# A change to a kernel

A Trainium2 kernel in raw Bass. Each change is traced through the code before it is run; then its result is given, and at the end why.

## The inputs

From the reference program:

~~~python
kernel_name = 'mk_seq_preln_d4_jaxref_r4_9a56f0'
~~~

The reference program's inputs, by name, type and shape:

~~~text
L0_attn_x: float32 [4, 512, 512]
L0_attn_Wq: float32 [512, 512]
L0_attn_Wk: float32 [512, 128]
L0_attn_Wv: float32 [512, 128]
L0_attn_Wo: float32 [512, 512]
L0_ffn_gate_w: float32 [1408, 512]
L0_ffn_up_w: float32 [1408, 512]
L0_ffn_down_w: float32 [512, 1408]
L0_ffn_gate_s: float32 [1408]
L0_ffn_up_s: float32 [1408]
L0_ffn_down_s: float32 [512]
L1_attn_ln_g: float32 [512]
L1_attn_ln_b: float32 [512]
L1_attn_Wq: float32 [512, 512]
L1_attn_bq: float32 [512]
L1_attn_Wk: float32 [512, 512]
L1_attn_bk: float32 [512]
L1_attn_Wv: float32 [512, 512]
L1_attn_bv: float32 [512]
L1_attn_Wo: float32 [512, 512]
L1_attn_bo: float32 [512]
L1_ffn_w_router: float32 [512]
L1_ffn_wq: float32 [512, 2048]
L1_ffn_bq: float32 [2048]
L1_ffn_wk: float32 [512, 1024]
L1_ffn_bk: float32 [1024]
L1_ffn_wv: float32 [512, 1024]
L1_ffn_bv: float32 [1024]
L1_ffn_wo: float32 [2048, 512]
L1_ffn_w_gate: float32 [512, 2048]
L1_ffn_w_up: float32 [512, 2048]
L1_ffn_w_down: float32 [2048, 512]
L1_ffn_ln1_w: float32 [512]
L1_ffn_ln2_w: float32 [512]
L2_attn_q_w: float32 [512, 512]
L2_attn_q_b: float32 [512]
L2_attn_kv_w: float32 [1024, 512]
L2_attn_kv_b: float32 [1024]
L2_attn_o_w: float32 [512, 512]
L2_ffn_w_fc: float32 [2048, 512]
L2_ffn_w_proj: float32 [512, 2048]
L3_attn_wq_comp: float32 [512, 128]
L3_attn_wq_up: float32 [128, 2048]
L3_attn_wk: float32 [512, 128]
L3_attn_wv: float32 [512, 128]
L3_attn_q_norm_w: float32 [128]
L3_attn_k_norm_w: float32 [128]
L3_attn_sink_logit: float32 [16]
L3_attn_out_w1: float32 [4, 512, 512]
L3_attn_out_w2: float32 [2048, 512]
L3_ffn_lut: float32 [16]
L3_ffn_gate_idx: int32 [1376, 512]
L3_ffn_up_idx: int32 [1376, 512]
L3_ffn_down_idx: int32 [512, 1376]
~~~

## The kernel

This version passes the check below. Parts that the changes do not touch are left out, as marked.

~~~python
import numpy as np
import concourse.bass as bass
from concourse import mybir
from contextlib import ExitStack
F32 = mybir.dt.float32
F32R = mybir.dt.float32r
BF16 = mybir.dt.bfloat16
I32 = mybir.dt.int32
ACT = mybir.ActivationFunctionType
ALU = mybir.AluOpType
AX = mybir.AxisListType
P = 128
D = 512
DC = D // P
NB = 4
T = 512
TT = T // P
NT = NB * TT
# ... lines 19 to 27 stand in the diff
    def __call__(self, b, u):
        return self.sem, (b * self.per + (self.base + u) if self.per else self.base + u)
    def advance(self, n):
        self.base += n
# ... lines 32 to 35 left out
        for key, bank in jobs:
# ... lines 37 to 41 left out
    def bank(self, key):
        return self.where[key][0]
# ... lines 44 to 52 left out
    def fills(self, key):
        return self.full_c[self.where[key][0]].sem
# ... lines 55 to 69 left out
class Program:
    CONST_BYTES = 2624
    def __init__(self, nc, ins, out, ctx):
        self.nc, self.ins, self.out = nc, ins, out
        self.ctx = ctx
        self.ps = [ctx.enter_context(nc.psum_tensor(f"bank{k}", [P, 512], F32)) for k in range(8)]
        self.full = [Count(self.sem(f"bank_full{k}")) for k in range(8)]
        self.free = [Count(self.sem(f"bank_free{k}"), 1) for k in range(8)]
# ... lines 78 to 80 left out
        self.at = self.base
# ... lines 82 to 84 left out
        self.ident_b = self.sb("ident_b", [P, P], BF16)
        self.mask_b = self.sb("mask_b", [P, 2, P], BF16)
# ... lines 87 to 92 left out
        assert self.at - top <= self.CONST_BYTES, self.at - top
# ... lines 94 to 103 stand in the diff
        self.table_out = [Count(self.sem(f"table_out{i}")) for i in range(2)]
    def still(self, engine):
        engine.sem_inc(self.held[engine.engine], 1)
    def sem(self, name):
        return self.ctx.enter_context(self.nc.semaphore(name))
    def count(self, name, per=0, start=0):
        if name not in self.counts:
            self.counts[name] = Count(self.sem(name), start)
# ... lines 112 to 121 left out
    def sb(self, name, shape, dt, offset=None):
        size = int(np.prod(shape[1:])) * (2 if dt == BF16 else 4)
        size = (size + 31) // 32 * 32
        if offset is None:
            offset = self.at
            self.at += size
        assert offset + size <= SBUF_END, (name, offset + size)
        return self.nc.alloc_sbuf_tensor_at(name, shape, dt, offset=offset)
    def pair(self, name, shape):
        hi = self.sb(name + "_hi", shape, F32R)
        at = self.at
# ... lines 133 to 145 left out
    def norm_vector(self, dve, J, b, xn, clip=None):
# ... lines 147 to 203 left out
    def norm_lo_vector(self, dve, J, b, xT):
        c_hi = self.counts["xT_hi"]
        for tt in range(TT):
# ... lines 207 to 209 left out
            dve.tensor_tensor(xT[1][:, :, tt * P:(tt + 1) * P], bank[:, :].rearrange("p (c n) -> p c n", c=DC),
                              xT[0][:, :, tt * P:(tt + 1) * P].bitcast(F32), ALU.subtract).then_inc(J.frees(key), 1)
# ... lines 212 to 215 left out
def table_part(array, i):
    part = array[i // 2 // 3][i // 2 % 3]
    return part[:, i % 2 * TABLE_COLS:(i % 2 + 1) * TABLE_COLS]
def table_moves(prog, sp, first, last):
    def fetch(i):
        if i >= last:
# ... lines 222 to 234 stand in the diff
def table_steps(prog, pool, start, end):
    for n in range(start, end):
        i, s = n // TABLE_STEPS, n % TABLE_STEPS
        idx, total = prog.table_idx[i % 2], prog.table_sum[i % 2]
        if s == 0:
            pool.wait_ge(*prog.table_in[i % 2](0, 16 * (i // 2 + 1)))
            if i >= 2:
                pool.wait_ge(*prog.table_out[i % 2](0, 16 * (i // 2)))
            pool.tensor_scalar(total[:, :], idx[:, :], 0.0, prog.table_lut[:, 0:1], ALU.is_equal, ALU.mult).then_inc(prog.table_step.sem, 1)
        elif s == 1 or s % 2 == 0 and s < TABLE_STEPS - 1:
# ... lines 245 to 247 left out
            pool.tensor_scalar(prog.table_term[k % 3][:, :], idx[:, :], float(k), prog.table_lut[:, k:k + 1], ALU.is_equal,
                               ALU.mult).then_inc(prog.table_step.sem, 1)
        else:
# ... lines 251 to 256 stand in the diff
    def begin(self, pool, stage):
        pool.wait_ge(*self.prog.table_lut_in(0, 16 * stage))
    def run(self, pool):
        a, total = self.first * TABLE_STEPS, (self.last - self.first) * TABLE_STEPS
        table_steps(self.prog, pool, a + self.n * total // self.calls, a + (self.n + 1) * total // self.calls)
        self.n += 1
def split_weights(prog, act, dve, pieces, which):
    hi_done, lo_done = prog.counts["w_hi"], prog.counts["w_lo"]
    for i, (arrived, hi, lo, raw) in enumerate(pieces):
        if which == "hi":
            act.wait_ge(*arrived)
            act.activation(hi, raw, ACT.Copy).then_inc(hi_done.sem, 1)
        else:
            dve.wait_ge(*hi_done(0, i + 1))
            dve.tensor_tensor(lo, raw, hi.bitcast(F32), ALU.subtract).then_inc(lo_done.sem, 1)
def attention32(prog, name, kv_chunks, biased, share):
    nc, ins, ps, x = prog.nc, prog.ins, prog.ps, prog.x
    KC = kv_chunks
    HD = 32
    G = P // HD
    scale = HD ** -0.5
    split_y = KC == 1
    prog.at = prog.stage_at
# ... lines 280 to 290 left out
    Q, _ = prog.pair(name + "_Q", [P, DC, T])
    K, _ = prog.pair(name + "_K", [P, KC, T])
    V = prog.sb(name + "_V", [P, TT, KC * P], F32)
    WIDTH = (512, 512, 256)
# ... lines 295 to 301 stand in the diff
    rec = prog.sb(name + "_rec", [P, P], F32)
    sums = prog.sb(name + "_sums", [P, TT, HD], F32)
    spread = prog.sb(name + "_spread", [P, TT, P], F32)
    if biased:
        aff = prog.sb(name + "_aff", [P, 4, DC], F32)
        bv = prog.sb(name + "_bv", [P, DC], F32)
        wide = prog.sb(name + "_wide", [P, DC, P], F32, offset=at_pt)
        bo = prog.sb(name + "_bo", [P, D], F32)
    S_PARTS = [[(0, 3)], [(0, 2), (384, 0)], [(0, 1)]]
    T_PARTS = [[(0, 0)], [(0, 1), (384, 3)], [(0, 2)]]
# ... lines 312 to 314 left out
    ORDER = [("T", 0, c) for c in range(DC)] + [("qkv", 0, i) for i in range(len(QKV))]
# ... lines 316 to 342 left out
    for kind, at, k in ORDER:
# ... lines 344 to 347 left out
        elif kind in ("max", "exp"):
# ... lines 349 to 358 left out
    J = Jobs(prog.full, prog.free, jobs)
    full, vacant, read = (lambda key: J.full(key, 0)), (lambda key: J.vacant(key, 0)), (lambda key: J.read(key, 0))
# ... lines 361 to 363 left out
    c_const, c_init = prog.count("const_in"), prog.count("init")
    c_stat, c_mv, c_var, c_rstd = (prog.count(n) for n in ("stats", "mv", "var", "rstd"))
    c_xn, c_shift, c_rec = (prog.count(n) for n in ("xn", "shift", "rec"))
# ... lines 367 to 373 stand in the diff
        return at[0] * DC + at[1]
    def pv_done(at, j):
        return full(("sum", at)) if j == 2 else c_pv(0, 2 * unit(at) + j + 1)
    with nc.Block() as block:
        @block.sync
        def _(sp):
            for i, (w, n) in enumerate(((wq_raw, "Wq"), (wk_raw, "Wk"), (wv_raw, "Wv"), (wo_raw, "Wo"))):
# ... lines 381 to 386 stand in the diff
                            sp.dma_start(aff[:, i_, :], ins[f"{name}_{n_}"]).then_inc(c_const.sem, 16)
                        sp.dma_start(bv[:, :], ins[f"{name}_bv"]).then_inc(c_const.sem, 16)
            if biased:
                sp.dma_start(bo[:, :], ins[f"{name}_bo"].partition_broadcast(P)).then_inc(w_in[3].sem, 16)
            table_moves(prog, sp, *share)
        @block.gpsimd
        def _(pool):
# ... lines 394 to 415 left out
            table = TableShare(prog, share, len([1 for e in ORDER if e[0] == "exp"]))
# ... lines 417 to 440 left out
        def _(act):
# ... lines 442 to 448 left out
            for kind, at, k in ORDER:
# ... lines 450 to 461 left out
                elif kind == "qkv":
# ... lines 463 to 467 left out
                    to = (Q if what == "Q" else K)[0][:, c, :]
                    if biased:
                        col = 2 if what == "Q" else 3
# ... lines 471 to 495 left out
        def _(dve):
# ... lines 497 to 504 left out
            def normalise(b):
# ... lines 506 to 509 left out
                for tt in range(TT):
                    t = b * TT + tt
                    dve.tensor_scalar(xn[tt][:, :], x[:, t * D:(t + 1) * D], prog.mv[:, t, 0:1], prog.rstd[:, t:t + 1],
                                      ALU.subtract, ALU.mult).then_inc(c_xn.sem, 1)
            statistics(0)
            normalise(0)
            for kind, at, k in ORDER:
                if kind == "T":
# ... lines 518 to 520 left out
                    dve.tensor_tensor(xT[1][:, k, :], xT_raw[:, k, :], xT[0][:, k, :].bitcast(F32), ALU.subtract).then_inc(c_xlo.sem, 1)
                    if n == DC - 1:
                        for i, (w, raw, _) in enumerate(WEIGHTS):
                            dve.wait_ge(*c_whi(0, i + 1))
                            dve.tensor_tensor(w[1][:, :, :], raw[:, :, :], w[0][:, :, :].bitcast(F32), ALU.subtract).then_inc(c_wlo.sem, 1)
                        if biased:
                            dve.wait_ge(*c_const(0, 16 * n_const))
# ... lines 528 to 530 left out
                elif kind == "qkv" and QKV[k][0] != "V":
# ... lines 532 to 535 left out
                    if biased:
                        col = 2 if what == "Q" else 3
                        last = dve.scalar_tensor_tensor(pair[1][:, c, :], ps[J.bank(key)][:, :], aff[:, col, c:c + 1], pair[0][:, c, :].bitcast(F32),
                                                        ALU.add, ALU.subtract)
                    else:
# ... lines 541 to 546 stand in the diff
                        dve.wait_ge(*read("const"))
                        dve.sem_inc(c_init.sem, 1)
                    for f in range(3 * k, 3 * k + 3):
                        j, g = FILLS[f]
                        key = ("max", at, f)
                        dve.wait_ge(*full(key))
# ... lines 553 to 560 stand in the diff
                    hi = L[:, :, :].rearrange("p t (g r) -> p t g r", g=G)
                    for f in range(9, 12):
                        dve.wait_ge(*read(("max", at, f)))
                    if n:
                        before = n - 1
# ... lines 566 to 574 stand in the diff
                        normalise(at[0] + 1)
# ... lines 576 to 598 left out
        def _(pe):
            for kind, at, k in ORDER:
# ... lines 601 to 630 left out
                elif kind in ("max", "exp"):
# ... lines 632 to 635 left out
                    if kind == "exp" and k == 0:
                        pe.wait_ge(*read(("rows", at)))
                        if unit(at) == 0:
                            pe.wait_ge(*c_init(0, n_init))
                            pe.wait_ge(*c_const(0, 16 * n_const))
# ... lines 641 to 643 left out
                    for n in range(2):
                        for step in range(4 if kind == "exp" else 3):
                            for f in some:
                                j, g = FILLS[f]
                                parts = (S_PARTS if kind == "max" else T_PARTS)[j]
                                if n >= len(parts):
                                    continue
                                col, t = parts[n]
                                strip = slice(HD * g, HD * (g + 1))
                                out = ps[J.bank((kind, at, f))]
                                if step == 3:
                                    wide_ = (TT - t) * P
                                    pe.matmul(out[:, col:col + wide_], ones_r[HD * g:HD * g + 2, :], mrow[HD * g:HD * g + 2, t * P:T],
                                              start=False, stop=False, skip_group_check=True)
                                    continue
# ... lines 659 to 666 stand in the diff
                                              start=n == 0 and step == 0, stop=False, skip_group_check=True)
# ... lines 668 to 682 stand in the diff
                    pe.wait_ge(*vacant(key))
                    for qt in range(TT):
                        last = pe.transpose(ps[J.bank(key)][:, qt * P:(qt + 1) * P], L[:, qt, :].bitcast(F32), prog.ident[:, :])
                    last.then_inc(J.fills(key), 1)
                elif kind == "pv":
# ... lines 688 to 695 left out
                    for f in range(4 * k, 4 * k + 4):
                        pe.wait_ge(*read(("exp", at, f)))
                    for col, kt in T_PARTS[k]:
                        for g in range(G):
                            strip = slice(HD * g, HD * (g + 1))
# ... lines 701 to 705 left out
                    for col, kt in T_PARTS[k]:
                        for qt in range(kt, TT):
                            for g in range(G):
                                strip = slice(HD * g, HD * (g + 1))
# ... lines 710 to 713 left out
                elif kind == "bc":
                    key = (kind, at)
                    pe.wait_ge(*read(("sum", at)))
                    for qt in range(TT):
                        last = pe.matmul(ps[J.bank(key)][:, qt * P:(qt + 1) * P], spread[:, qt, :], rec[:, :], start=qt == 0, stop=qt == TT - 1,
                                         skip_group_check=True)
# ... lines 720 to 760 left out
    nc, ins, x = prog.nc, prog.ins, prog.x
# ... lines 762 to 778 left out
def feed_forward(prog, name, inter, scaled, store, share):
    nc, ins, ps, x = prog.nc, prog.ins, prog.ps, prog.x
    NJ = (inter + P - 1) // P
    width = [min(P, inter - j * P) for j in range(NJ)]
    prog.at = prog.stage_at
    at = prog.at
    W, W_raw = prog.pair(name + "_w", [P, NJ * 3 * D])
    early = prog.at
    xT, _ = prog.pair(name + "_xT", [P, DC, T])
# ... lines 788 to 798 left out
    c_const = prog.count("const_in")
    weights = ins[f"{name}_w"] if share else prog.table_w
    n_const = 3 if scaled else 0
# ... lines 802 to 811 left out
    J = Jobs(prog.full, prog.free, jobs)
    full, vacant, read = (lambda *key: J.full(key, 0)), (lambda *key: J.vacant(key, 0)), (lambda *key: J.read(key, 0))
# ... lines 814 to 817 left out
    def used(i):
        b, j = i // NJ, i % NJ
        return full("Y", b, TT - 1) if j == NJ - 1 else c_used(0, i - b + 1)
    with nc.Block() as block:
        @block.sync
        def _(sp):
            if scaled:
                sp.dma_start(gate_s[:, :], ins[f"{name}_gate_s"]).then_inc(c_const.sem, 16)
# ... lines 826 to 838 stand in the diff
                        t = b * TT + tt
# ... lines 840 to 843 left out
        def _(pool):
            def roots(b):
                r = slice(b * TT, (b + 1) * TT)
                pool.wait_ge(*c_mv(0, b + 1))
                pool.tensor_scalar(prog.var[:, 0, r], prog.mv[:, r, 1], 1e-5, None, ALU.add).then_inc(c_var.sem, 1)
# ... lines 849 to 857 stand in the diff
                    pool.wait_ge(*read("U", b, j))
# ... lines 859 to 862 left out
                    pool.tensor_tensor(h[i % 2][1][0:n, :], sg[i % 2][0:n, :], h[i % 2][0][0:n, :].bitcast(F32),
# ... lines 864 to 871 stand in the diff
                if j < NJ:
                    act.wait_ge(*w_in[j](0, 16))
                    act.activation(W[0][:, j * 3 * D:(j + 1) * 3 * D], W_raw[:, j * 3 * D:(j + 1) * 3 * D], ACT.Copy).then_inc(c_whi.sem, 1)
            def turned(b):
                for i, tt in enumerate(range(TT)):
# ... lines 877 to 880 left out
            for j in range(AHEAD):
# ... lines 882 to 887 stand in the diff
                    act.wait_ge(*full("G", b, j))
                    if i >= 2:
                        act.wait_ge(*c_lo(0, i - 1))
                    act.activation(sg[i % 2][0:n, :], ps[J.bank(("G", b, j))][0:n, :], ACT.Silu,
# ... lines 892 to 897 stand in the diff
        def _(dve):
# ... lines 899 to 906 left out
            def normalise(b, which):
                dve.wait_ge(*c_rstd(0, b + 1))
                for tt in which:
# ... lines 910 to 916 left out
                    dve.tensor_scalar(xn[tt % NX][:, :], x[:, t * D:(t + 1) * D], prog.mv[:, t, 0:1], prog.rstd[:, t:t + 1],
                                      ALU.subtract, ALU.mult).then_inc(c_xn.sem, 1)
            def rest(b):
                for tt in range(TT):
                    dve.wait_ge(*c_xhi(0, b * TT + tt + 1))
                    dve.tensor_tensor(xT[1][:, :, tt * P:(tt + 1) * P], ps[J.bank(("T", b, tt))][:, :].rearrange("p (c n) -> p c n", c=DC),
                                      xT[0][:, :, tt * P:(tt + 1) * P].bitcast(F32), ALU.subtract).then_inc(J.frees(("T", b, tt)), 1)
            def weight(j):
                if j < NJ:
                    dve.wait_ge(*c_whi(0, j + 1))
                    dve.tensor_tensor(W[1][:, j * 3 * D:(j + 1) * 3 * D], W_raw[:, j * 3 * D:(j + 1) * 3 * D],
                                      W[0][:, j * 3 * D:(j + 1) * 3 * D].bitcast(F32), ALU.subtract).then_inc(c_wlo.sem, 1)
            statistics(0)
            normalise(0, range(TT))
# ... lines 931 to 936 stand in the diff
                for j in range(NJ):
                    n = width[j]
                    dve.wait_ge(*full("U", b, j))
                    dve.wait_ge(*read("G", b, j))
                    up = ps[J.bank(("U", b, j))][0:n, :]
                    s = sg[(b * NJ + j) % 2][0:n, :]
# ... lines 943 to 945 left out
                        last = dve.tensor_tensor(s, up, s, ALU.mult)
# ... lines 947 to 952 stand in the diff
                        normalise(b + 1, range(NX))
# ... lines 954 to 1029 left out
def attention512(prog, name, share):
    nc, ins, ps, x = prog.nc, prog.ins, prog.ps, prog.x
    scale = 128 ** -0.5
    H = P // 2
    prog.at = prog.stage_at
# ... lines 1035 to 1039 left out
    xT, _ = prog.pair(name + "_xT", [P, DC, T])
    xn = [prog.sb(f"{name}_xn{i}", [P, D], F32) for i in range(TT)]
    at_u = prog.at
    U, _ = prog.pair(name + "_U", [P, TT, D])
    at_pt = prog.at
    PT, _ = prog.pair(name + "_PT", [P, TT, T])
    after = prog.at
    for n, at in (("v", at_pt), ("o", at_u)):
        prog.at = at
        w[n], raw[n] = prog.pair(f"{name}_w{n}", [P, DC, D])
    prog.at = after
# ... lines 1051 to 1058 left out
    bias = prog.sb(name + "_bias", [P, 3, DC], F32)
    bq = prog.sb(name + "_bq", [P, DC], F32)
    bo = prog.sb(name + "_bo", [P, D], F32)
    nm = prog.sb(name + "_nm", [P, TT], F32)
# ... lines 1063 to 1066 left out
    ORDER = [("T", 0, tt) for tt in range(TT)] + [("qk", 0, i) for i in range(len(QK))]
# ... lines 1068 to 1070 left out
        for qt in range(TT):
# ... lines 1072 to 1086 left out
    J = Jobs(prog.full, prog.free, [((kind, b, k), BANK[kind](k)) for kind, b, k in ORDER])
    full, vacant, read = (lambda *key: J.full(key, 0)), (lambda *key: J.vacant(key, 0)), (lambda *key: J.read(key, 0))
    bank = lambda *key: ps[J.bank(key)]
    w_in, c_const = [prog.count(f"w_in{i}") for i in range(4)], prog.count("const_in")
# ... lines 1091 to 1100 left out
    with nc.Block() as block:
        @block.sync
        def _(sp):
            for i, n in enumerate(("q", "k", "v", "o")):
                sp.dma_start(raw[n][:, :, :], ins[f"{name}_w{n}"].rearrange("(c p) n -> p c n", p=P)).then_inc(w_in[i].sem, 16)
                if i == 0:
                    sp.dma_start(bias[:, :, :], ins[name + "_bias"]).then_inc(c_const.sem, 16)
                    sp.dma_start(trig[:, :, :], ins["c_rope128"].rearrange("s p t -> p s t")).then_inc(c_const.sem, 16)
            table_moves(prog, sp, *share)
        @block.gpsimd
        def _(pool):
# ... lines 1112 to 1116 left out
                pool.tensor_tensor(prog.rstd[:, r], prog.var[:, 0, r], prog.mhalf[:, 0:TT], ALU.pow).then_inc(c_rstd.sem, 1)
# ... lines 1118 to 1124 stand in the diff
                elif kind == "qk":
# ... lines 1126 to 1139 left out
        def _(act):
# ... lines 1141 to 1143 left out
            def finish(n):
                hi, lo, whole = rope(n)
                act.wait_ge(*c_turn(0, n + 1))
                act.activation(hi, whole, ACT.Copy).then_inc(c_qkhi.sem, 1)
            act.wait_ge(*c_const(0, 32))
            act.activation(bq[:, :], bias[:, 0, :], ACT.Copy, scale=scale).then_inc(c_init.sem, 1)
            act.wait_ge(*c_init(0, 1))
            for kind, b, k in ORDER:
# ... lines 1152 to 1185 left out
                elif kind == "S":
# ... lines 1187 to 1193 left out
                    act.activation(Pr[t % 2][:, :], bank(*key)[:, :], ACT.Exp, bias=nm[:, k:k + 1],
                                   accum_out=rs[:, k:k + 1]).then_inc(J.frees(key), 1)
# ... lines 1196 to 1359 left out
    nc, ins, ps, x = prog.nc, prog.ins, prog.ps, prog.x
    NI = 4 * D // P
    prog.at = prog.stage_at
# ... lines 1363 to 1365 left out
    sums = prog.sb(name + "_sums", [P, 2], F32)
# ... lines 1367 to 1370 left out
    prog.at = scratch
    xT, _ = prog.pair(name + "_xT", [P, DC, T])
    xn = [prog.sb(f"{name}_xn{i}", [P, D], F32) for i in range(2)]
    h = [prog.sb(f"{name}_h{i}", [P, 4 * D], F32) for i in range(2)]
    hT, _ = prog.pair(name + "_hT", [P, NI, P])
# ... lines 1376 to 1434 left out
    J = Jobs(prog.full, prog.free, jobs)
# ... lines 1436 to 1554 left out
def window_attention(prog, name):
    nc, ins, ps, x = prog.nc, prog.ins, prog.ps, prog.x
    H, HG, HALF = 16, 4, 32
    NG = H // HG
    STEPS = TT * NG
    SC = P ** -0.5
    prog.at = prog.stage_at
# ... lines 1562 to 1564 left out
    w12, _ = prog.pair(name + "_w12", [P, H, D])
# ... lines 1566 to 1571 left out
    prog.at = scratch
    xT, _ = prog.pair(name + "_xT", [P, DC, T])
    xn = [prog.sb(f"{name}_xn{i}", [P, D], F32) for i in range(2)]
    compT, _ = prog.pair(name + "_compT", [P, T])
# ... lines 1576 to 1578 left out
    QT = [prog.sb(f"{name}_QT{i}", [P, HG * P], F32) for i in range(2)]
    KT = prog.sb(name + "_KT", [P, T], F32)
# ... lines 1581 to 1584 left out
    OT, _ = prog.pair(name + "_OT", [P, H, P])
# ... lines 1586 to 1590 left out
    small_in, c_const = prog.count("w_in"), prog.count("const_in")
# ... lines 1592 to 1660 left out
    ORDER = [("U", 0), ("R", 0), ("U", 1), ("S", 0)]
# ... lines 1662 to 1674 left out
    for kind, g in ORDER:
        jobs += step_jobs(kind, g)
    J = Jobs(prog.full, prog.free, jobs)
# ... lines 1678 to 1687 left out
    with nc.Block() as block:
# ... lines 1689 to 1814 left out
                        last = dve.tensor_reduce(small["mx"][:, i, 2 * j:2 * j + 2],
                                                 ps[3 + j][:, :].rearrange("p (h n) -> p h n", h=2)[:, :, lo:2 * P], AX.X, ALU.max,
                                                 negate=True)
                    last.then_inc(c["mx"].sem, 1)
# ... lines 1819 to 1823 left out
                    dve.tensor_tensor(small["nm"][:, i, :], small["mt"][:, i, :], sink[:, 1, heads], ALU.min).then_inc(c["nm"].sem, 1)
# ... lines 1825 to 1864 left out
        def _(pe):
            with pe.Fori(0, NB) as b:
# ... lines 1867 to 1891 left out
                for kind, g in ORDER:
# ... lines 1893 to 1930 left out
                    else:
# ... lines 1932 to 1937 left out
                                           hh == 0, hh == H - 1)
# ... lines 1939 to 1945 stand in the diff
    ST = S // P
    INTER = 2048
    prog.at = prog.stage_at
# ... lines 1949 to 1964 left out
    before = prog.sb(name + "_before", [P, TT, T], F32)
# ... lines 1966 to 1971 left out
    table = prog.sb(name + "_table", [P, TT, 3 * HALF + 2], F32)
    w_in = [prog.count(f"w_in{i}") for i in range(12)]
    c_const = prog.count("const_in")
# ... lines 1975 to 1994 left out
    J = Jobs(prog.full, prog.free, jobs)
    c_kept, c_diag, c_sel, c_hid = (prog.count("mod_" + n) for n in ("kept", "diag", "sel", "hidden"))
    n_chain_v = n_chain_p = 0
    with nc.Block() as block:
        @block.sync
        def _(sp):
            sp.dma_start(router[:, :], ins[name + "_w_router"].partition_broadcast(P)).then_inc(c_const.sem, 16)
            sp.dma_start(ln1[:, :], ins[name + "_ln1_w"].partition_broadcast(P)).then_inc(c_const.sem, 16)
            sp.dma_start(ln2[:, :], ins[name + "_ln2_w"].partition_broadcast(P)).then_inc(c_const.sem, 16)
# ... lines 2004 to 2006 left out
            for i in range(3):
                sp.dma_start(table[:, :, i * HALF:(i + 1) * HALF],
                             ins["c_trig128"][i].rearrange("(t p) h -> p t h", p=P)).then_inc(c_const.sem, 16)
# ... lines 2010 to 2020 stand in the diff
                st["n"] = n_p = 1 * b
                pool.wait_ge(*stats_c[1](0, b + 1))
# ... lines 2023 to 2029 stand in the diff
        def _(act):
# ... lines 2031 to 2045 left out
        def _(dve):
# ... lines 2047 to 2050 left out
            for b in range(NB):
# ... lines 2052 to 2072 left out
                for tt in range(TT):
                    link(dve.tensor_scalar(cmp_[:, :], s_row[:, :], score[:, tt:tt + 1], 0.0, ALU.is_gt, ALU.add,
                                           accum_out=rank[:, 0, tt:tt + 1]))
# ... lines 2076 to 2091 left out
        def _(pe):
            for b in range(NB):
# ... lines 2094 to 2113 left out
                for tt in range(TT):
                    first, end = b % 2 == 0 and tt == 0, b % 2 == 1 and tt == TT - 1
# ... lines 2116 to 2135 left out
    prog.at = mark
# ... lines 2137 to 2141 left out
    QT = prog.sb(name + "_QT", [P, HEADS, S], F32)
    KT = prog.sb(name + "_KT", [P, KVH, S], F32)
# ... lines 2144 to 2148 left out
    bias = prog.sb(name + "_bias", [1, 4096], F32, offset=at_ot)
    x1 = prog.sb(name + "_x1", [P, ST, D], F32)
    nm = prog.sb(name + "_nm", [P, 2, 4], F32)
    rs = prog.sb(name + "_rs", [P, 2, 4], F32)
    prog.at = at_ot
# ... lines 2154 to 2156 left out
    SC = HD ** -0.5
    QK = [("q", s, n) for n in range(4) for s in range(ST)] + [("k", s, n) for n in range(2) for s in range(ST)]
    VJ = [(s, n) for n in range(2) for s in range(ST)]
    AT = [(qt, m) for qt in range(ST) for m in range(KVH)]
# ... lines 2161 to 2181 left out
    J = Jobs(prog.full, prog.free, jobs)
# ... lines 2183 to 2298 left out
                dve.tensor_tensor(x1[:, s, :], ps[J.bank(("X", s))][:, :], rows_x[:, s, :], ALU.add).then_inc(J.frees(("X", s)), 1)
# ... lines 2300 to 2464 left out
def constants():
    f = np.float32
    i = np.arange(P)
# ... lines 2468 to 2473 stand in the diff
    for qt in range(TT):
        sums[:, qt, qt] = 1
# ... lines 2476 to 2482 stand in the diff
    }
    for width, name in ((128, "c_trig128"), (64, "c_trig64")):
        inv = (f(1.0) / np.power(f(10000.0), np.arange(0, width, 2, dtype=f) / f(width))).astype(f)
        ang = (np.arange(T, dtype=f)[:, None] * inv[None, :]).astype(f)
        out[name] = np.stack([np.cos(ang), np.sin(ang), -np.sin(ang)]).astype(f)
    cos, sin = out["c_trig128"][0].T, out["c_trig128"][1].T
    out["c_rope128"] = np.stack([np.concatenate([cos, cos]), np.concatenate([sin, -sin])])
    return out
def build(nc, ins, out):
# ... lines 2492 to 2502 stand in the diff
def kernel(**inputs):
    import concourse.bacc as bacc
    from concourse.bass_utils import run_bass_kernel_spmd
    a = {k: np.asarray(v) for k, v in inputs.items()}
# ... lines 2507 to 2546 left out
    ins = {k: nc.dram_tensor("in_" + k, v.shape, mybir.dt.from_np(v.dtype), kind="ExternalInput").ap() for k, v in arrays.items()}
# ... lines 2548 to 2551 left out
~~~

## The check

Each version is built for the chip and then run in the instruction-level simulator with its race detector on. The run must end, and the outputs must be finite and agree with the reference within bounds. A version can fail by a data race, a semaphore race, a deadlock, NaN or inf, wrong values, a read of memory that it has not written, or a refusal by the build. The simulator fills memory that was never written with NaN and refuses most reads of bytes that still belong to an earlier tile.

## Change 1, to the kernel above

~~~diff
--- before.py
+++ after.py
@@ -19,9 +19,11 @@
 NEG = -3.0e38
 SLOTS = 64
 SBUF_END = 229368
+U8 = mybir.dt.uint8
 TABLE_COLS = 256
 TABLE_STEPS = 31
 TABLE_PARTS = 66
+TABLE_TREE = (0, 44)
 class Count:
     def __init__(self, sem, start=0):
         self.sem, self.base, self.per = sem, start, 0
@@ -94,10 +96,19 @@
         self.stage_at = top + self.CONST_BYTES
         self.at = self.stage_at
         self.table_w = nc.dram_tensor("table_w", ins["f3_idx"].shape, F32).ap()
-        n, at = TABLE_COLS * 4, SBUF_END // 32 * 32 - 7 * TABLE_COLS * 4 - 64
+        n, at = TABLE_COLS * 4, SBUF_END // 32 * 32 - 7 * TABLE_COLS * 4 - 96
         self.table_idx = [self.sb(f"table_idx{i}", [P, TABLE_COLS], I32, offset=at + i * n) for i in range(2)]
         self.table_term = [self.sb(f"table_term{i}", [P, TABLE_COLS], F32, offset=at + (2 + i) * n) for i in range(3)]
         self.table_sum = [self.sb(f"table_sum{i}", [P, TABLE_COLS], F32, offset=at + (5 + i) * n) for i in range(2)]
+        self.tree_idx = self.sb("tree_idx", [P, TABLE_COLS], I32, offset=at)
+        self.tree_byte = self.nc.alloc_sbuf_tensor_at("tree_byte", [P, 4 * TABLE_COLS], U8, offset=at)
+        self.tree_bit = [[self.nc.alloc_sbuf_tensor_at(f"tree_bit{i}_{k}", [P, TABLE_COLS], U8, offset=at + n + (4 * i + k) * TABLE_COLS)
+                          for k in range(4)] for i in range(2)]
+        self.tree_value = [self.sb(f"tree_value{i}", [P, TABLE_COLS], F32, offset=at + (3 + i) * n) for i in range(4)]
+        self.tree_step = self.sb("tree_step", [P, 8], F32, offset=at + 7 * n + 64)
+        self.tree_in, self.tree_out = Count(self.sem("tree_in")), Count(self.sem("tree_out"))
+        self.tree_ready, self.tree_mask = Count(self.sem("tree_ready")), Count(self.sem("tree_mask"))
+        self.tree_leaf, self.tree_pick = Count(self.sem("tree_leaf")), Count(self.sem("tree_pick"))
         self.table_lut = self.sb("table_lut", [P, 16], F32, offset=at + 7 * n)
         self.table_step, self.table_lut_in = Count(self.sem("table_step")), Count(self.sem("table_lut_in"))
         self.table_in = [Count(self.sem(f"table_in{i}")) for i in range(2)]
@@ -222,13 +233,13 @@
             return
         if i >= 2:
             sp.wait_ge(*prog.table_step(0, (i - 2) * TABLE_STEPS + TABLE_STEPS - 2))
-        sp.dma_start(prog.table_idx[i % 2][:, :], table_part(prog.ins["f3_idx"], i)).then_inc(prog.table_in[i % 2].sem, 16)
+        sp.dma_start(prog.table_idx[i % 2][:, :], table_part(prog.ins["f3_idx"], TABLE_TREE[1] + i)).then_inc(prog.table_in[i % 2].sem, 16)
     sp.dma_start(prog.table_lut[:, :], prog.ins["f3_lut"].partition_broadcast(P)).then_inc(prog.table_lut_in.sem, 16)
     fetch(first)
     fetch(first + 1)
     for i in range(first, last):
         sp.wait_ge(*prog.table_step(0, (i + 1) * TABLE_STEPS))
-        sp.dma_start(table_part(prog.table_w, i), prog.table_sum[i % 2][:, :]).then_inc(prog.table_out[i % 2].sem, 16)
+        sp.dma_start(table_part(prog.table_w, TABLE_TREE[1] + i), prog.table_sum[i % 2][:, :]).then_inc(prog.table_out[i % 2].sem, 16)
         fetch(i + 2)
     for i in (last - 2, last - 1):
         sp.wait_ge(*prog.table_out[i % 2](0, 16 * (i // 2 + 1)))
@@ -251,6 +262,47 @@
             k = 15 if s == TABLE_STEPS - 1 else (s - 1) // 2
             pool.wait_ge(*prog.table_step(0, n if k == 15 else n - 1))
             pool.tensor_tensor(total[:, :], total[:, :], prog.table_term[k % 3][:, :], ALU.add).then_inc(prog.table_step.sem, 1)
+def tree_moves(prog, sp):
+    first, last = TABLE_TREE
+    sp.dma_start(prog.table_lut[:, :], prog.ins["f3_lut"].partition_broadcast(P)).then_inc(prog.table_lut_in.sem, 16)
+    for h in range(last + 1):
+        if h < last:
+            sp.wait_ge(*prog.tree_mask(0, 4 * h)) if h else None
+            sp.dma_start(prog.tree_idx[:, :], table_part(prog.ins["f3_idx"], h)).then_inc(prog.tree_in.sem, 16)
+        if h:
+            sp.wait_ge(*prog.tree_pick(0, 7 * h))
+            sp.dma_start(table_part(prog.table_w, h - 1), prog.tree_value[(h - 1) % 4][:, :]).then_inc(prog.tree_out.sem, 16)
+    sp.wait_ge(*prog.tree_out(0, 16 * last))
+def tree_masks(prog, dve, h):
+    if h >= TABLE_TREE[1]:
+        return
+    dve.wait_ge(*prog.tree_in(0, 16 * (h + 1)))
+    if h >= 2:
+        dve.wait_ge(*prog.tree_pick(0, 7 * (h - 1)))
+        dve.wait_ge(*prog.tree_leaf(0, 8 * (h - 1)))
+    low = prog.tree_byte[:, :].rearrange("p (n four) -> p n four", four=4)
+    for k in range(4):
+        dve.tensor_scalar(prog.tree_bit[h % 2][k][:, :], low[:, :, 0], 1 << k, None, ALU.bitwise_and).then_inc(prog.tree_mask.sem, 1)
+def tree_leaves(prog, act, h):
+    act.wait_ge(*prog.tree_mask(0, 4 * h + 1))
+    for k, (to, picked) in enumerate(((0, 0), (1, 0), (2, 0), (3, 0), (1, 1), (3, 2), (2, 3), (3, 4))):
+        if 7 * h + picked:
+            act.wait_ge(*prog.tree_pick(0, 7 * h + picked))
+        if k == 3 and h:
+            act.wait_ge(*prog.tree_out(0, 16 * h))
+        act.activation(prog.tree_value[(h + to) % 4][:, :], prog.tree_bit[h % 2][0][:, :], ACT.Identity, bias=prog.table_lut[:, 2 * k:2 * k + 1],
+                       scale=prog.tree_step[:, k:k + 1]).then_inc(prog.tree_leaf.sem, 1)
+def tree_picks(prog, dve, h):
+    dve.wait_ge(*prog.tree_mask(0, 4 * h + 4))
+    for n, (keep, other, bit, leaves, picked) in enumerate(((0, 1, 1, 2, 0), (2, 3, 1, 4, 0), (0, 2, 2, 0, 2), (1, 3, 1, 6, 0), (2, 3, 1, 8, 0),
+                                                            (1, 2, 2, 0, 5), (0, 1, 3, 0, 6))):
+        if leaves:
+            dve.wait_ge(*prog.tree_leaf(0, 8 * h + leaves))
+        else:
+            dve.wait_ge(*prog.tree_pick(0, 7 * h + picked))
+        prog.still(dve)
+        dve.copy_predicated(prog.tree_value[(h + keep) % 4][:, :], prog.tree_bit[h % 2][bit][:, :],
+                            prog.tree_value[(h + other) % 4][:, :]).then_inc(prog.tree_pick.sem, 1)
 class TableShare:
     def __init__(self, prog, parts, calls):
         self.prog, self.first, self.last, self.calls, self.n = prog, parts[0], parts[1], calls, 0
@@ -295,7 +347,8 @@
     at_pt = prog.at
     PT = [prog.sb(f"{name}_PT{j}", [P, G, n], F32) for j, n in enumerate(WIDTH)]
     O = prog.sb(name + "_O", [P, T], F32)
-    nm = prog.sb(name + "_nm", [P, TT, G], F32)
+    mx = prog.sb(name + "_mx", [P, TT, G], F32)
+    causal = prog.sb(name + "_causal", [P, T], F32)
     L = prog.sb(name + "_L", [P, TT, P], F32R)
     mrow = prog.sb(name + "_mrow", [P, T], F32R)
     ones_r = prog.sb(name + "_ones", [P, P], F32R)
@@ -367,7 +420,7 @@
     c_whi, c_wlo, c_xhi, c_xlo = (prog.count(n) for n in ("w_hi", "w_lo", "xT_hi", "xT_lo"))
     c_qk, c_nm, c_nm_hi, c_nm_lo, c_pv = (prog.count(n) for n in ("qk_hi", "nm", "nm_hi", "nm_lo", "pv"))
     c_ot_hi, c_ot_lo = (prog.count(n) for n in ("ot_hi", "ot_lo"))
-    n_const = 2 + (5 if biased else 0)
+    n_const = 3 + (5 if biased else 0)
     n_init = 1 + 1 + (2 if biased else 0)
     NQK = DC + KC
     def unit(at):
@@ -381,6 +434,7 @@
                 sp.dma_start(w[:, :, :], ins[f"{name}_{n}"].rearrange("(c p) n -> p c n", p=P)).then_inc(w_in[i].sem, 16)
                 if i == 0:
                     sp.dma_start(sums[:, :, :], ins["c_sums"]).then_inc(c_const.sem, 16)
+                    sp.dma_start(causal[:, :], ins["c_causal"]).then_inc(c_const.sem, 16)
                     sp.dma_start(spread[:, :, :], ins["c_spread"]).then_inc(c_const.sem, 16)
                     if biased:
                         for i_, n_ in enumerate(("ln_g", "ln_b", "bq", "bk")):
@@ -541,6 +595,8 @@
                         last = dve.tensor_tensor(pair[1][:, c, :], ps[J.bank(key)][:, :], pair[0][:, c, :].bitcast(F32), ALU.subtract)
                     last.then_inc(J.frees(key), 1)
                 elif kind == "max":
+                    if at == (0, 0) and k == 0:
+                        dve.wait_ge(*c_const(0, 16 * n_const))
                     if biased and at == (0, 0) and k == 0:
                         dve.wait_ge(*full("const"))
                         dve.tensor_tensor(bo[:, :], bo[:, :], ps[J.bank("const")][:, :], ALU.add).then_inc(J.frees("const"), 1)
@@ -553,8 +609,10 @@
                         if f == 0 and unit(at):
                             dve.wait_ge(*c_nm_lo(0, unit(at)))
                         for col, qt in S_PARTS[j]:
-                            last = dve.tensor_reduce(nm[:, qt, g:g + 1], ps[J.bank(key)][:, col:col + (qt + 1) * P],
-                                                     AX.X, ALU.max, negate=True)
+                            n = (qt + 1) * P
+                            last = dve.tensor_tensor_reduce(out=ps[J.bank(key)][:, col:col + n], in0=ps[J.bank(key)][:, col:col + n],
+                                                            in1=causal[:, T - n:T], scale=1.0, scalar=NEG, op0=ALU.add, op1=ALU.max,
+                                                            accum_out=mx[:, qt, g:g + 1])
                         last.then_inc(J.frees(key), 1)
                 elif kind == "rows":
                     n = unit(at)
@@ -566,9 +624,10 @@
                         dve.wait_ge(*full(("rows", (before // DC, before % DC))))
                     else:
                         dve.wait_ge(*c_init(0, n_init))
-                    dve.tensor_copy(hi[:, :, :, 0], nm[:, :, :]).then_inc(c_nm_hi.sem, 1)
+                    dve.tensor_scalar(hi[:, :, :, 0], mx[:, :, :], -1.0, None, ALU.mult).then_inc(c_nm_hi.sem, 1)
                     dve.wait_ge(*c_nm_hi(0, n + 1))
-                    dve.tensor_tensor(hi[:, :, :, 1], nm[:, :, :], hi[:, :, :, 0].bitcast(F32), ALU.subtract).then_inc(c_nm_lo.sem, 1)
+                    dve.scalar_tensor_tensor(hi[:, :, :, 1], mx[:, :, :], -1.0, hi[:, :, :, 0].bitcast(F32), ALU.mult,
+                                             ALU.subtract).then_inc(c_nm_lo.sem, 1)
                     if at[1] == 0 and at[0] + 1 < NB:
                         statistics(at[0] + 1)
                     elif at[1] == 2 and at[0] + 1 < NB:
@@ -659,8 +718,10 @@
                                 q, k_ = Q[step % 2], K[step // 2]
                                 if kind == "max":
                                     wide_ = (t + 1) * P
-                                    pe.matmul(out[:, col:col + wide_], q[strip, c, t * P:(t + 1) * P], k_[strip, c % KC, 0:wide_],
-                                              start=n == 0 and step == 0, stop=False, skip_group_check=True)
+                                    last = pe.matmul(out[:, col:col + wide_], q[strip, c, t * P:(t + 1) * P], k_[strip, c % KC, 0:wide_],
+                                                     start=n == 0 and step == 0, stop=step == 2, skip_group_check=True)
+                                    if step == 2 and n == len(parts) - 1:
+                                        last.then_inc(J.fills((kind, at, f)), 1)
                                 else:
                                     wide_ = (TT - t) * P
                                     pe.matmul(out[:, col:col + wide_], k_[strip, c % KC, t * P:(t + 1) * P], q[strip, c, t * P:T],
@@ -668,15 +729,11 @@
                     for f in some:
                         j, g = FILLS[f]
                         out = ps[J.bank((kind, at, f))]
-                        for col, t in (S_PARTS if kind == "max" else T_PARTS)[j]:
-                            if kind == "max":
-                                end_ = col + (t + 1) * P
-                                last = pe.matmul(out[:, end_ - P:end_], prog.ident_b[:, :], prog.mask_b[:, 1, :], start=False, stop=True,
-                                                 skip_group_check=True)
-                            else:
+                        if kind == "exp":
+                            for col, t in T_PARTS[j]:
                                 last = pe.matmul(out[:, col:col + P], prog.mask_b[:, 1, :], prog.ident_b[:, :], start=False, stop=True,
                                                  skip_group_check=True)
-                        last.then_inc(J.fills((kind, at, f)), 1)
+                            last.then_inc(J.fills((kind, at, f)), 1)
                 elif kind == "rows":
                     key = (kind, at)
                     pe.wait_ge(*c_nm_lo(0, unit(at) + 1))
@@ -826,13 +883,14 @@
                 sp.dma_start(up_s[:, :], ins[f"{name}_up_s"]).then_inc(c_const.sem, 16)
                 sp.dma_start(down_s[:, :], ins[f"{name}_down_s"].partition_broadcast(P)).then_inc(c_const.sem, 16)
             if not share:
+                sp.wait_ge(*prog.tree_out(0, 16 * TABLE_TREE[1]))
                 for i in range(2):
-                    sp.wait_ge(*prog.table_out[i](0, 16 * TABLE_PARTS // 2))
+                    sp.wait_ge(*prog.table_out[i](0, 16 * (TABLE_PARTS - TABLE_TREE[1]) // 2))
             for j in range(NJ):
                 sp.dma_start(W_raw[:, j * 3 * D:(j + 1) * 3 * D].rearrange("p (m d) -> p m d", m=3),
                              weights[j].rearrange("m p d -> p m d")).then_inc(w_in[j].sem, 16)
             if share:
-                table_moves(prog, sp, *share)
+                tree_moves(prog, sp)
             if store:
                 for b in range(NB):
                     for tt in range(TT):
@@ -849,9 +907,6 @@
                 pool.wait_ge(*c_var(0, b + 1))
                 pool.tensor_tensor(prog.rstd[:, r], prog.var[:, 0, r], prog.mhalf[:, 0:TT], ALU.pow).then_inc(c_rstd.sem, 1)
             roots(0)
-            if share:
-                table = TableShare(prog, share, NB * NJ)
-                table.begin(pool, 2)
             for b in range(NB):
                 for j in range(NJ):
                     n, i = width[j], b * NJ + j
@@ -864,8 +919,6 @@
                                        ALU.subtract).then_inc(c_lo.sem, 1)
                     if j == 3 and b + 1 < NB:
                         roots(b + 1)
-                    if share:
-                        table.run(pool)
         @block.scalar
         def _(act):
             def weight(j):
@@ -882,6 +935,9 @@
                 weight(j)
             if scaled:
                 act.wait_ge(*c_const(0, 16 * n_const))
+            if share:
+                act.wait_ge(*prog.table_lut_in(0, 32))
+                act.wait_ge(*prog.tree_ready(0, 1))
             for b in range(NB):
                 for j in range(NJ):
                     n, i = width[j], b * NJ + j
@@ -892,6 +948,8 @@
                                    scale=gate_s[:, j:j + 1] if scaled else 1.0).then_inc(J.frees(("G", b, j)), 1)
                     if b == 0:
                         weight(j + AHEAD)
+                    if share:
+                        tree_leaves(prog, act, i)
                 if b + 1 < NB:
                     turned(b + 1)
         @block.vector
@@ -931,6 +989,11 @@
             rest(0)
             for j in range(AHEAD):
                 weight(j)
+            if share:
+                dve.wait_ge(*prog.table_lut_in(0, 32))
+                two = prog.table_lut[:, :].rearrange("p (k two) -> p k two", two=2)
+                dve.tensor_tensor(prog.tree_step[:, :], two[:, :, 1], two[:, :, 0], ALU.subtract).then_inc(prog.tree_ready.sem, 1)
+                tree_masks(prog, dve, 0)
             if scaled:
                 dve.wait_ge(*c_const(0, 16 * n_const))
             for b in range(NB):
@@ -947,6 +1010,9 @@
                     last.then_inc(J.frees(("U", b, j)), 1)
                     if b == 0:
                         weight(j + AHEAD)
+                    if share:
+                        tree_picks(prog, dve, b * NJ + j)
+                        tree_masks(prog, dve, b * NJ + j + 1)
                     if j == 2 and b + 1 < NB:
                         statistics(b + 1)
                     if j == 6 and b + 1 < NB:
@@ -1118,7 +1184,7 @@
             roots(0)
             pool.wait_ge(*c_const(0, 32))
             table = TableShare(prog, share, 3 * NT)
-            table.begin(pool, 5)
+            table.begin(pool, 4)
             for kind, b, k in ORDER:
                 if kind in ("S", "PT", "PV"):
                     table.run(pool)
@@ -1939,7 +2005,7 @@
                         last.then_inc(J.fills(key) if n == NG - 1 else c["y_part"].sem, 1)
     J.close(NB)
     prog.close(NB, *loopc)
-def mixture_of_depths(prog, name, share):
+def mixture_of_depths(prog, name):
     nc, ins, ps, x = prog.nc, prog.ins, prog.ps, prog.x
     HD, HEADS, KVH, HALF = 128, 16, 8, 64
     S = NB * SLOTS
@@ -2010,11 +2076,8 @@
             for i in range(4):
                 src = WEIGHTS[i]
                 sp.dma_start(piece[i][:, :].rearrange("p (c n) -> p c n", c=src.shape[1]), src).then_inc(w_in[i].sem, 16)
-            table_moves(prog, sp, *share)
         @block.gpsimd
         def _(pool):
-            table = TableShare(prog, share, NB)
-            table.begin(pool, 4)
             for b in range(NB):
                 v = prog.var
                 link, st = chain(pool, chain_p)
@@ -2023,7 +2086,6 @@
                 prog.still(pool)
                 link(pool.tensor_scalar(v[:, 0, 0:TT], prog.mv[:, 0:TT, 1], 1e-5, None, ALU.add))
                 pool.tensor_tensor(prog.rstd[:, 0:TT], v[:, 0, 0:TT], prog.mhalf[:, 0:TT], ALU.pow).then_inc(stats_c[2].sem, 1)
-                table.run(pool)
             nonlocal n_chain_p
             n_chain_p = NB
         @block.scalar
@@ -2468,6 +2530,8 @@
     masks = np.zeros((2, P, P), f)
     masks[0][i[None, :] <= i[:, None]] = NEG
     masks[1][i[None, :] > i[:, None]] = NEG
+    causal = np.zeros((P, T), f)
+    causal[:, T - P:] = masks[1]
     sums = np.zeros((P, TT, 32), f)
     spread = np.zeros((P, TT, P), f)
     sums[:, 0, TT:] = 1
@@ -2476,7 +2540,7 @@
         for g in range(4):
             spread[32 * g + qt, qt, 32 * g:32 * g + 32] = 1
     out = {
-        "c_sums": sums, "c_spread": spread,
+        "c_sums": sums, "c_causal": causal, "c_spread": spread,
         "c_ident": np.eye(P, dtype=f), "c_ones": np.ones((P, P), f), "c_mhalf": np.full((P, 16), -0.5, f), "c_masks": masks,
         "c_before": (np.arange(T)[None, :] < np.arange(T)[:, None]).astype(f),
         "c_upper": (i[:, None] < i[None, :]).astype(f), "c_iota": np.broadcast_to(i.astype(f), (P, P)).copy(),
@@ -2492,11 +2556,11 @@
     with ExitStack() as ctx:
         prog = Program(nc, ins, out, ctx)
         load(prog)
-        attention32(prog, "a0", 1, False, (0, 14))
-        feed_forward(prog, "f0", 1408, True, False, (14, 30))
-        attention32(prog, "a1", DC, True, (30, 46))
-        mixture_of_depths(prog, "m1", (46, 50))
-        attention512(prog, "a2", (50, 66))
+        attention32(prog, "a0", 1, False, (0, 9))
+        feed_forward(prog, "f0", 1408, True, False, True)
+        attention32(prog, "a1", DC, True, (9, 18))
+        mixture_of_depths(prog, "m1")
+        attention512(prog, "a2", (18, 22))
         ternary_feed_forward(prog, "f2")
         window_attention(prog, "a3")
         feed_forward(prog, "f3", 1376, False, True, None)
~~~

### Trace

1. Hunks in order.
 - Header: `U8`, `TABLE_TREE = (0, 44)`.
 - `Program`: table base down 32 bytes; `tree_idx`, `tree_byte`, `tree_bit`, `tree_value`, `tree_step` and six semaphores.
 - `table_moves`: parts shifted by 44.
 - New `tree_moves`, `tree_masks`, `tree_leaves`, `tree_picks`.
 - `attention32`: `nm` becomes `mx`; `causal` added; `n_const` up by one; a `c_const` wait; reduction becomes `tensor_tensor_reduce`; the "rows" pair negates `mx`; PE drops the mask matmul for "max" and moves the fill increment.
 - `feed_forward`: Pool's table work leaves; tree calls on SP, ACT, DVE; f3's waits change.
 - `attention512` begins at stage 4; `mixture_of_depths` loses its share; constants gain `c_causal`; `build` gets new shares.

2. Layout. 229368 // 32 * 32 = 229344; less 7168 and 96 gives 222080. `tree_idx` takes the first 1024 bytes, the eight masks of 256 bytes take +1024 to +3072, and four values take +3072 to +7168. `table_lut` holds 64 bytes at +7168 and `tree_step` 32 at +7232, ending exactly at 229344. The tree names alias the `table_*` buffers, but a0's moves finish their stores inside a0's block and f0 uses only the tree names. Stage tensors grow by 2048 bytes (`causal`) in attention32 only; the weights there are in left-out lines, so a total cannot be formed.

3. Part counts. f0 has NJ = 11 and NB = 4, so i runs 0 to 43, matching 44 tree parts. The rest is 22: shares (0,9), (9,18), (18,22). At the start of a1, `fetch(9)` uses buffer 1 and Pool waits 16 * 5; parts 1, 3, 5, 7, 9 make five increments of 16. The last indices 20 and 21 reach 16 * 11 = 176 on each `table_out`, and f3 waits 16 * 22 // 2 = 176. Part 44 + 21 = 65 maps to `array[10][2]`. The counts agree.

4. LUT stages. Loads occur in a0, f0, a1, a2, giving 16, 32, 48, 64. f0 waits 32, a2 waits 64 through `begin(pool, 4)`. The a1 call is left out, but its place in the sequence did not move.

5. Is the selection right? Leaves write lut pair k as `lut[2k] + bit0 * (lut[2k+1] - lut[2k])`, with slots 0,1,2,3,1,3,2,3. Picks: slot 1 into 0 on bit 1 (entries 0-3); slot 3 into 2 (4-7); slot 2 into 0 on bit 2 (0-7). Leaf 4 refills slot 1 after pick 1, leaf 5 slot 3 after pick 2; pick 4 merges them (8-11). Leaf 6 refills slot 2 after pick 3, leaf 7 slot 3 after pick 4; pick 5 merges (12-15). Pick 6 joins slots 1 and 2 on bit 2, pick 7 joins 0 and 1 on bit 3. Masks hold 0 or 2, 4, 8, and nonzero selects. Only bit 0, used arithmetically, must be 0 or 1, and it is. The result lands in slot h % 4, which the store reads.

6. Does a pick read a value before it is complete? Picks with `leaves` nonzero wait 8h + 2, 4, 6, 8; the others wait picks 2, 5, 6 of the part. Pick 7 reads slot 0 from pick 3 and slot 1 from pick 6; waiting 7h + 6 covers both. Masks are guarded by `tree_mask(0, 4 * h + 4)`. Every read has its wait.

7. Can a leaf overwrite a value still being stored? For h = 1 slots are 1, 2, 3, 0; slot 0 holds part 0's result. It is leaf 3's target, and `if k == 3 and h` waits `tree_out` 16. For h = 43 the wait is 688 = 43 * 16. Could a later store fill that count early, as the Trainium skill's DMA page warns for a shared semaphore? Store h needs pick 7(h+1), which needs leaf 3 of part h, which already waited for store h-1. One store is in flight at a time, and the same argument through the masks covers `tree_in`.

8. Masks and index. SP refetches `tree_idx` after `tree_mask` 4h, thus after all four reads of part h-1. `tree_masks` for h >= 2 waits picks 7(h-1) and leaves 8(h-1), releasing `tree_bit[h % 2]` from part h-2. For h = 0 and 1 the buffers have no earlier user in the block. Call 44 returns at once.

9. Deadlock across SP, ACT, DVE. SP at h: fetch h after masks 4h, then store h-1 after picks 7h. ACT at part h needs store h-1; DVE's masks(h+1) need fetch h+1, which needs only masks 4(h+1) and the previous store. Part 0 starts because `tree_masks(prog, dve, 0)` precedes the loop and fetch 0 waits for nothing. SP's weight DMAs come first and wait on nothing in f0. ACT runs `weight(j + AHEAD)` before its leaves, and DVE's `weight(j + AHEAD)` stands before its picks. At the batch end `turned(b + 1)` follows leaf work whose picks DVE reaches first. `tree_ready` is set before DVE enters the loop. No cycle appears in the printed lines.

10. Operands. `copy_predicated` has SBUF operands all at partition 0, so the quadrant hang does not apply; `still` precedes it. ACT takes [P,1] scale and bias pointers. The Trainium skill's scalar-operand text converts narrow streams to fp32 on the Vector engine; for ACT reading uint8 it says nothing specific. Identity is among the cheap functions present in each set. `bitwise_and` works byte to byte in raw-bit mode.

11. `tensor_tensor_reduce` takes one input from PSUM, one from SBUF, and writes fp32 back to PSUM in place; the Trainium skill's PSUM page permits one PSUM tensor input and 4-byte writes. For qt = 3, n = 512 uses all of `causal`; for qt = 0, n = 128 uses `T - 128:T`, exactly `masks[1]`. Row q, column k > q gets NEG, the orientation the removed identity matmul gave. -3.0e38 plus a score stays finite, and the max begins at NEG. `c_causal` arrives under the third const DMA: a0 waits 48; a1 issues 3 + 5 = 8 and waits 128.

12. PE's moved increment. For parts [(0,2),(384,0)] the increment sits at n = 1, step 2, the last write to that bank; for single-part banks at n = 0, step 2. Matmuls complete in program order, so one increment covers the earlier ones. The second part starts with its bits cleared by the first matmul's flag and overwrites disjoint columns. DVE's in-place write happens before `J.frees`, so PE cannot refill a bank under it. For "exp" the increment remains after the mask matmuls.

13. "rows". `hi` becomes -mx rounded; `lo` is mx * -1 minus hi after `c_nm_hi`. These are the old values. `mx` is protected by the frees of fills 9-11 and by `c_nm_lo` at f = 0. Closed.

14. Removed Pool work in f0 and m1 took only table waits with it; f3 gains `tree_out` 704 before reading `table_w`, beside 176 on both `table_out`.

15. Weighing. No fault follows from the printed lines. The riskiest new access is leaf 3 reusing the slot being stored, closed by `act.wait_ge(*prog.tree_out(0, 16 * h))`. Remaining doubt is the builder's acceptance of the fused reduce and byte-mask operands, and the unseen stage totals. The forecast is a pass.

Verdict before the run: it passes the check (chance of passing: 77 in 100).

### Result

The version read memory that it had not written, or went out of bounds.

~~~text
RuntimeError: Attempt to read data for sbuf tensor tree_byte_67 (id: 24) accessed memory that's potentially conflicting with
  - tree_idx_66 (line 140, 
~~~

## Trying a fix

The message refuses a read through `tree_byte` because its bytes conflict with `tree_idx`; line 140 belongs to `tree_idx` and is the `alloc_sbuf_tensor_at` return in `sb`. Change 1 places both names at `offset=at`, 256 four-byte words and 1024 bytes, as two separate tensors. `tree_moves` writes part h under the name `tree_idx`; `tree_masks` waits for `tree_in` and then reads the bytes under `tree_byte`, a name that nothing writes. The wait orders the accesses but does not make the second tensor the owner of the data. The repair has to read the low bytes through the tensor that the DMA wrote, so a byte view of `tree_idx` replaces the second allocation. That keeps the DMA free of a cast. `tree_bit`, `tree_value` and `tree_step` are written and read under their own names.

~~~diff
--- before.py
+++ after.py
@@ -102,5 +102,4 @@
         self.table_sum = [self.sb(f"table_sum{i}", [P, TABLE_COLS], F32, offset=at + (5 + i) * n) for i in range(2)]
         self.tree_idx = self.sb("tree_idx", [P, TABLE_COLS], I32, offset=at)
-        self.tree_byte = self.nc.alloc_sbuf_tensor_at("tree_byte", [P, 4 * TABLE_COLS], U8, offset=at)
         self.tree_bit = [[self.nc.alloc_sbuf_tensor_at(f"tree_bit{i}_{k}", [P, TABLE_COLS], U8, offset=at + n + (4 * i + k) * TABLE_COLS)
                           for k in range(4)] for i in range(2)]
@@ -281,5 +280,5 @@
         dve.wait_ge(*prog.tree_pick(0, 7 * (h - 1)))
         dve.wait_ge(*prog.tree_leaf(0, 8 * (h - 1)))
-    low = prog.tree_byte[:, :].rearrange("p (n four) -> p n four", four=4)
+    low = prog.tree_idx[:, :].bitcast(U8).rearrange("p (n four) -> p n four", four=4)
     for k in range(4):
         dve.tensor_scalar(prog.tree_bit[h % 2][k][:, :], low[:, :, 0], 1 << k, None, ALU.bitwise_and).then_inc(prog.tree_mask.sem, 1)
~~~

With the byte view, the DMA's write and the four mask reads name one tensor, so the conflict should go; offsets, counts and waits stay the same. The new risk is `bitcast` from a 4-byte to a 1-byte type, since the printed uses keep the element size: it must widen the last dimension from 256 to 1024. The first fault may also have hidden one in the leaves, the byte-mask picks or the fused reduction, which weighs on the chance moderately. Chance of passing: 74 in 100.

The patched version passed the check.

The run confirms that reading through `tree_idx` ends the conflict and that `bitcast` to `U8` is accepted here; the patched version was not run on a chip. The patch only quiets the check: address, bytes, instructions and waits stay as they were. It gives up no overlap and no part of the change. The two hunks belong together, and no run tested either alone. The printed lines show no second place to mend.

## Why change 1 failed

The deciding rule is the checker's: most reads under one tensor's name of bytes last written under another's are refused. It comes from the message and the stated check. Before the change, Pool read each index part as `table_idx`, the name the DMA had written.

On a chip the address and the bytes are the same either way. The wait is for the full 16, which the Trainium skill's DMA page says means all data has landed, so only the checker objects.

The trace in hindsight. Step 2 is where it went wrong. It saw that "The tree names alias the `table_*` buffers" and closed that by time, but its byte layout leaves `tree_byte` out. Step 8 then took "all four reads of part h-1" as reads of `tree_idx`. The waits it traced are right, but they settle order, not whose bytes are read.

Asking who writes each new name before its first read would have shown it: no printed line does so for this one. Step 6's "Every read has its wait" is true of the picks and says nothing of ownership.

The addresses and counts recomputed agree: 222080 to 229344, 688, 704 and 176. Step 15's "No fault follows from the printed lines" is false, since both definitions, the DMA and the read are printed. Its doubt about the byte-mask operands, the fused reduce and the stage totals was not borne out: the patched version keeps all three and passed.

Two smaller slips decide nothing. Step 2's "f0 uses only the tree names" is too wide, since `tree_moves` writes `prog.table_lut` and `tree_leaves` reads it; that buffer overlaps no tree buffer. Step 11 calls `c_causal` the third const DMA, but the diff issues it second, between `c_sums` and `c_spread`; the full counts of 48 and 128 cover it in either place.

To carry over. When a change gives one SBUF address two tensor names, check for every read that the bytes were last written under that same name; a correct semaphore wait does not satisfy this checker. A view of the written tensor, such as `bitcast`, keeps one owner.
